# A change to a kernel

A Trainium2 kernel in raw Bass. Each change is traced through the code before it is run; then its result is given, and at the end why.

## The inputs

From the reference program:

~~~python
kernel_name = 'mk_decoder_postln_d2_seqx_r4_54d250'
~~~

The reference program's inputs, by name, type and shape:

~~~text
x: float32 [4, 1024, 256]
ctx_768: float32 [4, 77, 192]
L0_attn_w_attn: float32 [256, 768]
L0_attn_b_attn: float32 [768]
L0_attn_la_attn: float32 [256, 16]
L0_attn_lb_attn: float32 [16, 768]
L0_attn_w_proj: float32 [256, 256]
L0_attn_b_proj: float32 [256]
L0_attn_la_proj: float32 [256, 16]
L0_attn_lb_proj: float32 [16, 256]
L0_attn_kv_scale: float32 []
L0_attn_kv_zero_point: float32 []
L0_xattn_Wq: float32 [256, 256]
L0_xattn_bq: float32 [256]
L0_xattn_Wk: float32 [192, 256]
L0_xattn_bk: float32 [256]
L0_xattn_Wv: float32 [192, 256]
L0_xattn_bv: float32 [256]
L0_xattn_Wo: float32 [256, 256]
L0_xattn_bo: float32 [256]
L0_ffn_w1: float32 [1024, 256]
L0_ffn_conv_w: float32 [1024, 1, 3]
L0_ffn_conv_b: float32 [1024]
L0_ffn_w2: float32 [256, 1024]
L1_attn_A: float32 [64]
L1_attn_B_w: float32 [64, 256]
L1_attn_B_b: float32 [64]
L1_attn_C_w: float32 [256, 64]
L1_attn_C_b: float32 [256]
L1_attn_D_w: float32 [256, 256]
L1_attn_D_b: float32 [256]
L1_xattn_Wq: float32 [256, 1024]
L1_xattn_Wk: float32 [192, 1024]
L1_xattn_Wv: float32 [192, 1024]
L1_xattn_Wo: float32 [1024, 256]
L1_xattn_bo: float32 [256]
L1_ffn_ln1_g: float32 [256]
L1_ffn_ln1_b: float32 [256]
L1_ffn_w1: float32 [1024, 256]
L1_ffn_b1: float32 [1024]
L1_ffn_ln2_g: float32 [1024]
L1_ffn_ln2_b: float32 [1024]
L1_ffn_w2: float32 [256, 1024]
L1_ffn_b2: float32 [256]
~~~

## The kernel

This version passes the check below. Parts that the changes do not touch are left out, as marked.

~~~python
from contextlib import ExitStack
import numpy as np
import concourse.bass as bass
from concourse import mybir
from concourse.alu_op_type import AluOpType as ALU
F32 = mybir.dt.float32
BF16 = mybir.dt.bfloat16
ACT = mybir.ActivationFunctionType
AX = mybir.AxisListType
B, S, D = 4, 1024, 256
P = 128
NT = B * S // P
NC = S // P
KD = D // P
H0, DH0 = 16, 16
NCTX, DC = 77, 192
HID = 1024
KH = HID // P
STATE = 64
RANK = 16
LORA_SCALE = 2.0
SC = H0 * NCTX
VR, VN = 112, SC // 112
BANK = 512
MAGIC = 1.5 * 2.0 ** 23
# ... lines 26 to 28 left out
def landed(i, n):
    return 16 * (i // n + 1)
class Stage:
    def __init__(self, nc, name):
        self.nc, self.name, self.held = nc, name, []
    def sems(self, names):
        got = [self.nc.alloc_semaphore(f"{self.name}_{n}") for n in names.split()]
        self.held += got
        return got
    def slots(self, name, n):
        return self.sems(" ".join(f"{name}{u}" for u in range(n)))
# ... lines 40 to 43 left out
def decoder(nc, A, out):
    V, G, C, T, SP = nc.vector, nc.gpsimd, nc.scalar, nc.tensor, nc.sync
    top = ExitStack()
    def sb(ctx, name, shape, dt=F32):
        return ctx.enter_context(nc.sbuf_tensor(name, shape, dt))
    def ring(ctx, name, n, shape, dt=F32):
        return [sb(ctx, f"{name}{u}", shape, dt) for u in range(n)]
    PS = top.enter_context(nc.psum_tensor("PS", [P, 8 * BANK], F32))
    def bank(i, n=1):
        return PS[:, i * BANK:(i + n) * BANK]
    X = sb(top, "X", [P, NT, D])
# ... lines 55 to 58 left out
    x_rows = A["x"].rearrange("b s d -> (b s) d")
# ... lines 60 to 63 left out
    def row(name):
        return A[name].partition_broadcast(P)
    def transposes(src, dst, n):
        idm = identb if src.dtype == BF16 else ident
        for i in range(n):
            last = T.transpose(dst[:, i * P:(i + 1) * P], src[:, i * P:(i + 1) * P], idm[:, :])
        return last
    class Norm:
        def __init__(self, st, ctx, name, width, n=4):
            self.n, self.k, self.w = n, -(-width // BANK), min(BANK, width)
            self.six = ring(ctx, f"{name}_six", n, [P, 2, 6])
            self.mv, self.ve = ring(ctx, f"{name}_mv", n, [P, 2]), ring(ctx, f"{name}_ve", n, [P, 1])
            self.rs = ring(ctx, f"{name}_rs", n, [P, 1])
            self.stats_done, self.aggr_done, self.ve_done, self.rstd_done = st.sems(
                f"{name}_stats {name}_aggr {name}_ve {name}_rstd")
        def dve_stats(self, i, src):
            six = self.six[i % self.n]
            for h in range(self.k):
                V.bn_stats(six[:, h, :], src[:, h * self.w:(h + 1) * self.w]).then_inc(self.stats_done, 1)
        def dve_moments(self, i):
            u = i % self.n
            V.wait_ge(self.stats_done, self.k * (i + 1))
            V.bn_aggr(self.mv[u][:, :], self.six[u][:, 0:self.k, :].rearrange("p a b -> p (a b)")).then_inc(self.aggr_done, 1)
            V.wait_ge(self.aggr_done, i + 1)
            V.tensor_scalar(self.ve[u][:, :], self.mv[u][:, 1:2], EPS, None, ALU.add).then_inc(self.ve_done, 1)
        def pool_rstd(self, i):
            u = i % self.n
            G.wait_ge(self.ve_done, i + 1)
            G.tensor_tensor(self.rs[u][:, :], self.ve[u][:, :], neghalf[:, :], ALU.pow).then_inc(self.rstd_done, 1)
        def dve_apply(self, i, dst, src):
            u = i % self.n
# ... lines 95 to 102 stand in the diff
        def dve_max(self, i, src):
            V.tensor_reduce(self.amax[i % self.n][:, :], src, AX.X, ALU.max, apply_absolute_value=True).then_inc(self.max_done, 1)
        def dve_clip(self, i):
# ... lines 106 to 111 stand in the diff
            V.reciprocal(self.qs[u][:, :], self.amax[u][:, :]).then_inc(self.inv_done, 1)
        def dve_factor(self, i):
            u = i % self.n
# ... lines 115 to 121 stand in the diff
            return V.tensor_scalar(dst, tmp, MAGIC, None, ALU.subtract)
    st = Stage(nc, "init")
    i_zero, i_ident = st.sems("zero ident")
    def pool_init():
        G.memset(ident[:, :], 0.0).then_inc(i_zero, 1)
        G.wait_ge(i_zero, 1)
        G.affine_select(out=ident[:, :], in_=ident[:, :], compare_op=ALU.not_equal, fill=1.0,
                        base=0, pattern=[[-1, P]], channel_multiplier=1).then_inc(i_ident, 1)
    def dve_init():
        V.memset(ones[:, :], 1.0)
        V.memset(neghalf[:, :], -0.5)
# ... lines 133 to 150 left out
    def project_qkv():
        ctx, st = ExitStack(), Stage(nc, "qkv")
        w, bias = sb(ctx, "wqkv", [P, KD, 3 * D]), sb(ctx, "bqkv", [P, 3 * D])
        la, laT, lb = ring(ctx, "la", 2, [P, KD, RANK]), ring(ctx, "laT", 2, [RANK, D]), ring(ctx, "lb", 2, [RANK, 3 * D])
        xs, xT, kvf = ring(ctx, "xs", 4, [P, D]), ring(ctx, "xT", 4, [P, D]), ring(ctx, "kvf", 4, [P, 2 * D])
        kv_in, lora_in0, lora_in1, bias_in, kv_step, la_turned, la_ready, lora_made, w_ready = st.sems(
# ... lines 157 to 159 left out
        tr, xT_done, mm, y_done, clip_done, round_done, bias_ready = st.sems("tr xT mm y clip round bias_ready")
# ... lines 161 to 163 left out
        def sp():
            SP.dma_start(kvs[:, 0:1], A["L0_attn_kv_scale"].partition_broadcast(P)).then_inc(kv_in, 16)
            SP.dma_start(zp[:, :], A["L0_attn_kv_zero_point"].partition_broadcast(P)).then_inc(kv_in, 16)
            for f, (w_, w_name, la_name, lb_name, n, _) in enumerate(folds):
                SP.dma_start(la[f][:, :, :], A["L0_attn_" + la_name].rearrange("(k p) n -> p k n", p=P)).then_inc(lora_in[f], 16)
                SP.dma_start(lb[f][:, 0:n], A["L0_attn_" + lb_name]).then_inc(lora_in[f], 16)
                SP.dma_start(w_[:, :, :], A["L0_attn_" + w_name].rearrange("(k p) n -> p k n", p=P)).then_inc(lora_in[f], 16)
            SP.dma_start(bias[:, :], row("L0_attn_b_attn")).then_inc(bias_in, 16)
            SP.dma_start(bp[:, :], row("L0_attn_b_proj")).then_inc(bias_in, 16)
            for i in range(NT):
                if i >= 4:
                    SP.wait_ge(tr, i - 3)
                SP.dma_start(xs[i % 4][:, :], x_rows[tokens(i), :]).then_inc(x_in[i % 4], 16)
        def pe():
# ... lines 178 to 182 left out
            for f, (_, _, _, _, n, b0) in enumerate(folds):
                T.wait_ge(la_ready, f + 1)
                for j, (k, c, m) in enumerate(pieces(n)):
                    T.matmul(bank(b0 + j)[:, 0:m], laT[f][:, k * P:(k + 1) * P], lb[f][:, c:c + m],
                             start=True, stop=True).then_inc(lora_made, 1)
            T.wait_ge(w_ready, 6)
            for j in range(NT + 1):
                if j >= 1:
# ... lines 191 to 199 left out
                    last.then_inc(mm, 1)
                if j < NT:
                    T.wait_ge(x_in[j % 4], landed(j, 4))
                    if j >= 4:
                        T.wait_ge(xT_done, j - 3)
                    transposes(xs[j % 4], bank(j % 4), KD).then_inc(tr, 1)
        def act():
# ... lines 207 to 209 left out
            for i in range(NT):
                C.wait_ge(tr, i + 1)
                if i >= 4:
                    C.wait_ge(mm, i - 3)
                C.copy(xT[i % 4][:, :], bank(i % 4)[:, 0:D]).then_inc(xT_done, 1)
        def dve():
# ... lines 216 to 219 left out
            V.tensor_scalar(kvs[:, 2:3], kvs[:, 2:3], MAGIC, MAGIC, ALU.add, ALU.subtract).then_inc(kv_step, 1)
# ... lines 221 to 226 left out
            V.tensor_scalar(bias[:, 0:D], bias[:, 0:D], kvs[:, 0:1], None, ALU.mult).then_inc(bias_ready, 1)
            V.tensor_scalar(bias[:, D:], bias[:, D:], kvs[:, 1:2], zp[:, :], ALU.mult, ALU.add).then_inc(bias_ready, 1)
# ... lines 229 to 235 left out
            for j in range(NT + 2):
                if j >= 2:
                    i = j - 2
                    f = kvf[i % 4]
                    V.wait_ge(clip_done, i + 1)
                    V.tensor_scalar(f[:, :], f[:, :], MAGIC, MAGIC, ALU.add, ALU.subtract).then_inc(round_done, 1)
# ... lines 242 to 244 left out
                if 1 <= j <= NT:
# ... lines 246 to 248 left out
                    V.wait_ge(mm, i + 1)
                    V.scalar_tensor_tensor(pair_view(Q, i), acc[:, 0:D].rearrange("p (h d) -> p h d", d=32), kvs[:, 0:1],
                                           bias[:, 0:D].rearrange("p (h d) -> p h d", d=32), ALU.mult, ALU.add)
                    V.scalar_tensor_tensor(f[:, :], acc[:, D:3 * D], kvs[:, 1:2], bias[:, D:], ALU.mult, ALU.add).then_inc(y_done, 1)
                    V.wait_ge(y_done, i + 1)
                    V.tensor_scalar(f[:, :], f[:, :], 0.0, 255.0, ALU.max, ALU.min).then_inc(clip_done, 1)
# ... lines 255 to 260 left out
    def self_attention():
        ctx, st = ExitStack(), Stage(nc, "attn")
# ... lines 263 to 274 left out
        m_zero, m_made, ready = st.sems("m_zero m_made ready")
        KE_done, vone_done, split, KT_tr, KT_done, QT1_tr, QT1_done, s_done, m_done, neg, QT2_tr, QT2_done = st.sems(
            "KE vone split KT_tr KT QT1_tr QT1 s m neg QT2_tr QT2")
        t_done, e_done, pv_done, OT_done, O_tr, fin = st.sems("t e pv OT O_tr fin")
# ... lines 279 to 285 left out
        def pe():
            def scores(i, j):
                e, at = j // NB, 0
                buf, rows = bank(j % 2), slice(64 * e, 64 * e + 48)
# ... lines 290 to 305 left out
            def by_key(i, j):
                e, at = j % 2, 0
                buf, rows = bank(3 + j % 3), slice(64 * e, 64 * e + 51)
# ... lines 309 to 503 left out
    class Cross:
        def __init__(self, layer):
            self.L = f"L{layer}_xattn_"
            self.narrow = layer == 0
            self.dh = 16 if self.narrow else 64
            self.nblk, self.hb = H0 * self.dh // P, P // self.dh
            self.wdt, self.inner = self.hb * NCTX, H0 * self.dh
            self.meets = [(i, j) for i in range(VN) for j in range(self.nblk)
                          if j * self.wdt < (i + 1) * VR and (j + 1) * self.wdt > i * VR]
            self.ctx = ph = ExitStack()
            L, nblk = self.L, self.nblk
            self.bo, self.hm, self.bcol = sb(ph, L + "bo", [P, D]), sb(ph, L + "hm", [P, self.hb]), sb(ph, L + "bcol", [P, 3, nblk])
            if self.narrow:
                self.KX = sb(ph, L + "KX", [P, nblk, B, self.wdt])
                self.VB = sb(ph, L + "VB", [VR, len(self.meets), B, P])
                self.wq = sb(ph, L + "wq", [P, KD, self.inner])
                self.wo = sb(ph, L + "wo", [P, nblk, D])
            else:
                self.M = sb(ph, L + "M", [P, KD, B, SC])
                self.VW = sb(ph, L + "VW", [VR, VN, B, D])
# ... lines 524 to 542 left out
            ctx_s, wk = sb(pre, L + "ctx", [NCTX, B, DC]), sb(pre, L + "wk", [P, 2, inner])
# ... lines 544 to 727 left out
    def cross_layer0(XQ, RS):
        x = Cross(0)
        x.prepare()
        ctx, st = x.ctx, Stage(nc, "cross0")
        wdt, nblk, bo, bcol = x.wdt, x.nblk, x.bo, x.bcol
        cx, oT = ring(ctx, "cx", 2, [P, D]), ring(ctx, "c_oT", 2, [P, D])
        xT, qT, aT = ring(ctx, "d_xT", 2, [P, D]), ring(ctx, "d_qT", 2, [P, D]), ring(ctx, "d_aT", 2, [P, D])
        xb, s = ring(ctx, "d_xb", 4, [P, D]), ring(ctx, "d_s", 4, [P, SC])
# ... lines 736 to 750 left out
        def on(i):
            return 0 <= i < NT
# ... lines 753 to 757 left out
        def pe():
            tb = bank(3)[:, D:2 * D].bitcast(BF16)
            for j in range(LAST + 1):
# ... lines 761 to 792 left out
                if on(f):
# ... lines 794 to 798 left out
                    transposes(X[:, f, :], bank(3), KD).then_inc(d_tr, 1)
# ... lines 800 to 830 left out
        def dve():
            V.memset(XQ[:, :, :, 0:W:W - 1], 0.0)
            V.memset(RS[:, :, 0:W:W - 1], 0.0)
            for j in range(LAST + 1):
                p, sc, c, q, o = j - 5, j - 4, j - 1, j - 8, j - 6
                if on(p):
                    V.wait_ge(d_exp, p + 1)
                    V.tensor_reduce(den[p % 4][:, :], by_head(s[p % 4][:, :]), AX.X, ALU.add).then_inc(d_den, 1)
# ... lines 839 to 849 left out
                if on(sc):
                    V.wait_ge(d_clip, sc + 1)
                    V.tensor_reduce(mx[sc % 4][:, :], by_head(s[sc % 4][:, :]), AX.X, ALU.max).then_inc(d_mx, 1)
                    V.wait_ge(d_mx, sc + 1)
                    V.tensor_sub(by_head(s[sc % 4][:, :]), by_head(s[sc % 4][:, :]), over_keys(mx[sc % 4])).then_inc(d_sub, 1)
                if on(c):
                    V.wait_ge(c_y, c + 1)
                    nC.dve_stats(c, cx[c % 2])
                    nC.dve_moments(c)
                if on(q):
                    V.wait_ge(d_xn, q + 1)
                    qE.dve_max(q, X[:, q, :])
                    qE.dve_clip(q)
                if on(c):
                    nC.dve_apply(c, X[:, c, :], cx[c % 2][:, :]).then_inc(c_xn, 1)
                if on(q):
                    qE.dve_inverse(q)
                    qE.dve_factor(q)
                    qE.dve_scale(q, et[q % 2][:, :], X[:, q, :])
# ... lines 869 to 871 left out
                    qE.dve_round(q, eq[q % 2][:, :], et[q % 2][:, :]).then_inc(e_xq, 1)
                    V.tensor_copy(dsc[q % 2][:, :], qE.amax[q % 4][:, :].broadcast_to([P, P])).then_inc(e_ds, 1)
                if on(o):
                    V.wait_ge(d_mm, o + 1)
                    V.wait_ge(d_xb, o + 1)
                    V.tensor_add(xb[o % 4][:, :], bank(7)[:, 0:D], xb[o % 4][:, :]).then_inc(d_y, 1)
                    V.wait_ge(d_y, o + 1)
                    nD.dve_stats(o, xb[o % 4])
                    nD.dve_moments(o)
                    nD.dve_apply(o, X[:, o, :], xb[o % 4][:, :]).then_inc(d_xn, 1)
        def act():
            tb = bank(3)[:, D:2 * D].bitcast(BF16)
            for j in range(LAST + 1):
                e, c, sc, f, o, p = j - 9, j - 1, j - 4, j - 3, j - 6, j - 5
                if on(e):
                    at = (e // B) * P + 1
                    C.wait_ge(e_bc, e + 1)
                    C.copy(XQ[:, :, e % B, at:at + P], tb[:, 0:D].rearrange("p (k n) -> p k n", k=KD)).then_inc(e_xqT, 1)
                    C.copy(RS[:, e % B, at:at + P], bank(3)[:, 0:P]).then_inc(e_rsb, 1)
                if on(c):
                    C.wait_ge(c_tr, c + 1)
                    C.copy(oT[c % 2][:, :], bank(7)[:, 0:D]).then_inc(c_oT, 1)
                if on(f):
                    C.wait_ge(d_tr, f + 1)
                    C.copy(xT[f % 2][:, :], bank(3)[:, 0:D]).then_inc(d_xT, 1)
                if on(o):
                    C.wait_ge(d_o, o + 1)
                    C.copy(aT[o % 2][:, :], bank(7)[:, 0:D]).then_inc(d_aT, 1)
                if on(f):
# ... lines 901 to 903 left out
                    for q in range(nblk):
                        last = C.activation(qT[f % 2][:, q * P:(q + 1) * P], bank(3)[:, q * P:(q + 1) * P], ACT.Identity,
                                            bias=bcol[:, 0, q:q + 1], scale=1.0)
# ... lines 907 to 910 left out
                if on(p):
# ... lines 912 to 914 left out
                    C.copy(pT[p % 2][:, :], PS[0:VR, 4 * BANK:4 * BANK + VN * P]).then_inc(d_pT, 1)
        def pool():
            for j in range(LAST + 1):
                p, c, a, f, o = j - 5, j - 1, j, j - 3, j - 6
                if on(p):
                    G.wait_ge(d_rden, p + 1)
                    G.tensor_tensor(by_head(s[p % 4][:, :]), by_head(s[p % 4][:, :]), over_keys(den[p % 4]), ALU.mult).then_inc(d_p, 1)
                if on(a):
                    G.wait_ge(x_in[a % 2], landed(a, 2))
                    G.tensor_tensor(cx[a % 2][:, :], cx[a % 2][:, :], bp[:, :], ALU.add).then_inc(c_xb, 1)
                if on(c):
                    nC.pool_rstd(c)
                if on(f):
                    G.wait_ge(c_xn, f + 1)
                    if f >= 4:
                        G.wait_ge(d_xn, f - 3)
                    G.tensor_tensor(xb[f % 4][:, :], X[:, f, :], bo[:, :], ALU.add).then_inc(d_xb, 1)
                if on(o):
                    nD.pool_rstd(o)
        sp()
        pe()
        dve()
        act()
        pool()
# ... lines 939 to 945 stand in the diff
        def prepare(self):
            name, rows, cols, wT, scale = self.name, self.rows, self.cols, self.wT, self.scale
            kr, kc = rows // P, cols // P
            pre, st = ExitStack(), Stage(nc, name)
            w, wb = sb(pre, name + "_w", [P, kr, cols]), sb(pre, name + "_wb", [P, kr, cols], BF16)
            part, inv = sb(pre, name + "_part", [P, 1]), sb(pre, name + "_inv", [P, 1])
            w_in, summed, total, step, rounded, turned, copied = st.sems("w_in summed total step rounded turned copied")
            def sp():
                SP.dma_start(w[:, :, :], self.dram.rearrange("(k p) n -> p k n", p=P)).then_inc(w_in, 16)
            def dve():
                V.wait_ge(w_in, 16)
                V.tensor_reduce(part[:, :], w[:, :, :], AX.XY, ALU.add, apply_absolute_value=True).then_inc(summed, 1)
                V.wait_ge(total, 1)
                V.tensor_scalar(scale[:, :], bank(0)[:, 0:1], 1.0 / (rows * cols), 1e-5, ALU.mult, ALU.max).then_inc(step, 1)
                V.wait_ge(step, 1)
                V.reciprocal(inv[:, :], scale[:, :]).then_inc(step, 1)
                V.wait_ge(step, 2)
                V.tensor_scalar(w[:, :, :], w[:, :, :], inv[:, :], 1.0, ALU.mult, ALU.min).then_inc(step, 1)
                V.wait_ge(step, 3)
                V.tensor_scalar(w[:, :, :], w[:, :, :], -1.0, MAGIC, ALU.max, ALU.add).then_inc(step, 1)
                V.wait_ge(step, 4)
                V.tensor_scalar(wb[:, :, :], w[:, :, :], MAGIC, None, ALU.subtract).then_inc(rounded, 1)
# ... lines 968 to 974 stand in the diff
                T.wait_ge(rounded, 1)
                for c in range(kc):
                    tb = bank(c % 8).bitcast(BF16)
                    for r in range(kr):
                        last = T.transpose(tb[:, r * P:(r + 1) * P], wb[:, r, c * P:(c + 1) * P], identb[:, :])
                    last.then_inc(turned, 1)
            sp()
            dve()
            pe()
            st.end()
            pre.close()
    class Recurrence:
        def __init__(self, ctx):
            self.ST, self.BU = sb(ctx, "ST", [P, 2, S]), sb(ctx, "BU", [P, 2, S])
            self.aexp, self.bb = sb(ctx, "aexp", [P, 1]), sb(ctx, "bb", [P, 1])
            self.BwT, self.CwT = sb(ctx, "BwT", [P, KD, STATE]), sb(ctx, "CwT", [P, D])
            self.DwT, self.cd = sb(ctx, "DwT", [P, KD, D]), sb(ctx, "cd", [P, D])
            self.zero = sb(ctx, "zero", [P, 1])
        def prepare(self):
# ... lines 994 to 996 left out
            in_, turned = st.sems("in turned")
            def sp():
                for h in range(2):
                    rows = slice(64 * h, 64 * h + 64)
                    SP.dma_start(self.aexp[rows, :], A["L1_attn_A"].rearrange("(n a) -> n a", a=1)).then_inc(in_, 16)
                    SP.dma_start(self.bb[rows, :], A["L1_attn_B_b"].rearrange("(n a) -> n a", a=1)).then_inc(in_, 16)
                    SP.dma_start(cwt[:, :, h, :], A["L1_attn_C_w"].rearrange("(k p) n -> p k n", p=P)).then_inc(in_, 16)
                SP.dma_start(bw[:, :], A["L1_attn_B_w"]).then_inc(in_, 16)
                SP.dma_start(dw[:, :, :], A["L1_attn_D_w"].rearrange("(k p) n -> p k n", p=P)).then_inc(in_, 16)
# ... lines 1006 to 1020 left out
                V.wait_ge(in_, 160)
                V.tensor_add(self.cd[:, :], self.cd[:, :], db[:, :])
                for k in range(KD):
                    V.wait_ge(turned, k + 1)
                    V.tensor_copy(self.BwT[:, k, :], bank(k)[:, 0:STATE])
                    V.tensor_copy(self.CwT[:, k * P:(k + 1) * P], bank(k)[:, P:2 * P])
                    V.tensor_copy(self.DwT[:, k, :], bank(k)[:, 2 * P:4 * P])
            sp()
            pe()
            act()
            dve()
            st.end()
# ... lines 1033 to 1039 stand in the diff
        cw, cb, sc2 = sb(ctx, "f_cw", [P, KH, 3]), sb(ctx, "f_cb", [P, KH]), sb(ctx, "f_sc2", [P, 1])
        HW = P + 2
        h, c0, g = ring(ctx, "f_h", 2, [P, KH, HW]), ring(ctx, "f_c0", 2, [P, KH, P]), ring(ctx, "f_g", 2, [P, KH, P])
        tmp, hq, hqT = ring(ctx, "f_tmp", 2, [P, HID]), ring(ctx, "f_hq", 2, [P, HID], BF16), ring(ctx, "f_hqT", 2, [P, HID], BF16)
        y, xT, ds = ring(ctx, "f_y", 2, [P, D]), ring(ctx, "f_xT", 2, [P, D]), ring(ctx, "f_ds", 4, [P, 1])
        conv_in, conv_ready, f_mm, f_h, f_cm, f_cC, f_cL, f_cR, f_tanh, f_silu = st.sems(
            "conv_in conv_ready mm h cm cC cL cR tanh silu")
        f_gtr, f_hq, f_ds, f_hqtr, f_hqT, f_mm2, f_y, f_xn, f_xtr, f_xT, f_bmm, f_bu, step = st.sems(
            "gtr hq ds hqtr hqT mm2 y xn xtr xT bmm bu step")
        qF, nF = Quant(st, ctx, "qF", least=2e-5), Norm(st, ctx, "nF", D)
        def on(i):
            return 0 <= i < NT
        def sp():
            with nc.allow_non_contiguous_dma("convolution weights"):
                SP.dma_start(cw[:, :, :], A["L0_ffn_conv_w"].rearrange("(j p) a k -> p j (a k)", p=P)).then_inc(conv_in, 16)
                SP.dma_start(cb[:, :], A["L0_ffn_conv_b"].rearrange("(j p) -> p j", p=P)).then_inc(conv_in, 16)
        def rows(i):
            return slice(64 * (i % 2), 64 * (i % 2) + 64)
        def pe():
            for j in range(NT + 3):
                a, c, d = j, j - 2, j - 3
                if on(d):
# ... lines 1062 to 1064 left out
                    transposes(hq[d % 2], bank(6).bitcast(BF16), KH).then_inc(f_hqtr, 1)
                if on(c):
                    T.wait_ge(f_silu, c + 1)
                    if c >= 1:
                        T.wait_ge(qF.scaled_done, c)
                    transposes(g[c % 2][:, :, :].rearrange("p k n -> p (k n)"), bank(4, 2), KH).then_inc(f_gtr, 1)
                if on(d):
# ... lines 1072 to 1074 left out
                    for k in range(KH):
                        last = T.matmul(bank(7)[:, 0:D], hqT[d % 2][:, k * P:(k + 1) * P], w2.wT[:, k, :], start=k == 0, stop=k == KH - 1)
                    last.then_inc(f_mm2, 1)
                if on(a):
# ... lines 1079 to 1082 left out
                    for q in range(KH):
                        at = (q // 3) * BANK + (q % 3) * HW
                        for k in range(KD):
                            last = T.matmul(PS[:, at:at + HW], w1.wT[:, k, q * P:(q + 1) * P],
                                            XQ[:, k, a % B, (a // B) * P:(a // B) * P + HW], start=k == 0, stop=k == KD - 1)
                    last.then_inc(f_mm, 1)
                if on(d):
# ... lines 1090 to 1092 left out
                    transposes(X[:, d, :], bank(3), KD).then_inc(f_xtr, 1)
                    T.wait_ge(f_xT, d + 1)
                    for k in range(KD):
                        last = T.matmul(bank(3)[rows(d), D:D + P], R.BwT[:, k, :], xT[d % 2][:, k * P:(k + 1) * P],
                                        start=k == 0, stop=k == KD - 1)
                    last.then_inc(f_bmm, 1)
        def dve():
            V.wait_ge(conv_in, 32)
            V.tensor_scalar(cw[:, :, :], cw[:, :, :], w1.scale[:, :], None, ALU.mult).then_inc(conv_ready, 1)
            V.tensor_scalar(sc2[:, :], w2.scale[:, :], 0.5, None, ALU.mult).then_inc(conv_ready, 1)
            V.wait_ge(conv_ready, 2)
            def tap(i, k, src, dst):
                for q in range(KH):
                    last = V.scalar_tensor_tensor(dst[i % 2][:, q, :], h[i % 2][:, q, k:k + P], cw[:, q, k:k + 1],
                                                  src[i % 2][:, q, :], ALU.mult, ALU.add)
                return last
            for j in range(NT + 3):
                a, b, c, d = j, j - 1, j - 2, j - 3
                if on(d):
# ... lines 1112 to 1114 left out
                    V.tensor_copy(hqT[d % 2][:, :], bank(6).bitcast(BF16)).then_inc(f_hqT, 1)
                if on(c):
                    V.wait_ge(f_gtr, c + 1)
                    qF.dve_max(c, bank(4, 2))
                if on(d):
                    V.wait_ge(f_mm2, d + 1)
                    V.scalar_tensor_tensor(y[d % 2][:, :], bank(7)[:, 0:D], ds[d % 4][:, :], X[:, d, :], ALU.mult, ALU.add).then_inc(f_y, 1)
# ... lines 1122 to 1126 left out
                if on(d):
                    V.wait_ge(f_y, d + 1)
                    nF.dve_stats(d, y[d % 2])
                if on(c):
                    qF.dve_clip(c)
                if on(d):
                    nF.dve_moments(d)
                if on(c):
                    qF.dve_inverse(c)
# ... lines 1136 to 1138 left out
                if on(d):
                    nF.dve_apply(d, X[:, d, :], y[d % 2][:, :]).then_inc(f_xn, 1)
                if on(c):
                    qF.dve_factor(c)
                    qF.dve_scale(c, tmp[c % 2][:, :], bank(4, 2))
# ... lines 1144 to 1146 left out
                if on(c):
                    if c >= 2:
                        V.wait_ge(f_hqtr, c - 1)
                    qF.dve_round(c, hq[c % 2][:, :], tmp[c % 2][:, :]).then_inc(f_hq, 1)
                if on(b):
                    V.wait_ge(f_tanh, b + 1)
                    gf = g[b % 2][:, :, :].rearrange("p j n -> p (j n)")
                    V.scalar_tensor_tensor(gf, c0[b % 2][:, :, :].rearrange("p j n -> p (j n)"), 1.0, gf, ALU.add, ALU.mult).then_inc(f_silu, 1)
                if on(d):
                    V.wait_ge(f_bmm, d + 1)
                    V.tensor_scalar(R.BU[rows(d), (d % B) // 2, (d // B) * P:(d // B) * P + P], bank(3)[rows(d), D:D + P],
                                    R.bb[rows(d), :], None, ALU.add).then_inc(f_bu, 1)
                if on(a):
                    V.wait_ge(f_mm, a + 1)
                    for q0, k in ((0, 3), (3, 3), (6, 2)):
                        rs = RS[:, a % B, (a // B) * P:(a // B) * P + HW]
                        last = V.tensor_mul(h[a % 2][:, q0:q0 + k, :], bank(q0 // 3)[:, 0:k * HW].rearrange("p (j n) -> p j n", j=k),
                                            rs.unsqueeze(1).broadcast_to([P, k, HW]))
                    last.then_inc(f_h, 1)
                if on(c):
                    V.tensor_scalar(ds[c % 4][:, :], qF.amax[c % 4][:, :], sc2[:, :], None, ALU.mult).then_inc(f_ds, 1)
        def act():
            WIN = S // NT
            def states(t0, t1):
                for t in range(t0, t1):
                    if t % P == 0:
                        C.wait_ge(f_bu, B * (t // P) + B)
                    for n in range(2):
                        if t:
                            C.wait_ge(step, 2 * t - 1 + n)
                        C.activation(R.ST[:, n, t:t + 1], R.ST[:, n, t - 1:t] if t else R.zero[:, :], ACT.Tanh,
                                     bias=R.BU[:, n, t:t + 1], scale=R.aexp[:, :]).then_inc(step, 1)
            for j in range(NT + 8):
# ... lines 1180 to 1182 left out
                if on(b):
                    C.wait_ge(f_cR, b + 1)
                    C.activation(c0[b % 2][:, :, :], g[b % 2][:, :, :], ACT.Tanh, scale=0.5).then_inc(f_tanh, 1)
                if on(w):
                    states(WIN * w + WIN // 2, WIN * w + WIN)
        def pool():
            for j in range(NT + 3):
                b, d = j - 1, j - 3
                if on(b):
# ... lines 1192 to 1196 left out
                    G.tensor_tensor(c0[b % 2][:, :, :], h[b % 2][:, :, 1:P + 1], cw[:, :, 1:2].broadcast_to([P, KH, P]), ALU.mult).then_inc(f_cm, 1)
# ... lines 1198 to 1208 left out
    def cross_layer1(R):
        x = Cross(1)
        x.prepare()
        ctx, st = x.ctx, Stage(nc, "cross1")
        bo = x.bo
        ib, iT = ring(ctx, "i_xb", 2, [P, D]), ring(ctx, "i_xT", 2, [P, D])
        xT, xb, s = ring(ctx, "l_xT", 2, [P, D]), ring(ctx, "l_xb", 4, [P, D]), ring(ctx, "l_s", 4, [P, SC])
        mx, den = ring(ctx, "l_mx", 4, [P, H0]), ring(ctx, "l_den", 4, [P, H0])
        pT = ring(ctx, "l_pT", 2, [VR, VN * P])
        i_tr, i_xT, i_mm, i_xb, i_y, i_xn = st.sems("i_tr i_xT i_mm i_xb i_y i_xn")
        d_tr, d_xT, d_xb, d_sc, d_mx, d_sub, d_exp, d_den, d_rden, d_p, d_ptr, d_pT, d_mm, d_y, d_xn = st.sems(
# ... lines 1220 to 1226 left out
        def on(i):
            return 0 <= i < NT
        def pe():
            for j in range(LAST + 1):
                c, sc, f, o, p = j - 1, j - 4, j - 3, j - 6, j - 5
                if on(c):
# ... lines 1233 to 1236 left out
                    transposes(X[:, c, :], bank(7), KD).then_inc(i_tr, 1)
# ... lines 1238 to 1247 left out
                if on(c):
                    T.wait_ge(i_xT, c + 1)
                    rows = slice(64 * (c % 2), 64 * (c % 2) + 64)
                    for k in range(KD):
                        T.matmul(bank(7)[:, 0:D], iT[c % 2][:, k * P:(k + 1) * P], R.DwT[:, k, :], start=k == 0, stop=False)
                    T.matmul(bank(7)[:, 0:D], R.ST[rows, (c % B) // 2, (c // B) * P:(c // B) * P + P], R.CwT[rows, :],
                             start=False, stop=True).then_inc(i_mm, 1)
                if on(f):
# ... lines 1256 to 1258 left out
                    transposes(X[:, f, :], bank(3), KD).then_inc(d_tr, 1)
# ... lines 1260 to 1276 left out
        def dve():
            for j in range(LAST + 1):
                p, sc, c, o = j - 5, j - 4, j - 1, j - 6
                if on(p):
                    V.wait_ge(d_exp, p + 1)
                    V.tensor_reduce(den[p % 4][:, :], by_head(s[p % 4][:, :]), AX.X, ALU.add).then_inc(d_den, 1)
# ... lines 1283 to 1288 left out
                if on(sc):
                    V.wait_ge(d_sc, sc + 1)
                    V.tensor_reduce(mx[sc % 4][:, :], by_head(PS[:, 0:SC]), AX.X, ALU.max).then_inc(d_mx, 1)
# ... lines 1292 to 1295 left out
                if on(c):
                    V.wait_ge(i_y, c + 1)
                    nI.dve_stats(c, ib[c % 2])
                    nI.dve_moments(c)
                    nI.dve_apply(c, X[:, c, :], ib[c % 2][:, :]).then_inc(i_xn, 1)
                if on(o):
                    V.wait_ge(d_mm, o + 1)
                    V.wait_ge(d_xb, o + 1)
                    V.tensor_add(xb[o % 4][:, :], bank(7)[:, 0:D], xb[o % 4][:, :]).then_inc(d_y, 1)
                    V.wait_ge(d_y, o + 1)
                    nD.dve_stats(o, xb[o % 4])
                    nD.dve_moments(o)
                    nD.dve_apply(o, X[:, o, :], xb[o % 4][:, :]).then_inc(d_xn, 1)
        def act():
            for j in range(LAST + 1):
                c, sc, f, p = j - 1, j - 4, j - 3, j - 5
                if on(c):
                    C.wait_ge(i_tr, c + 1)
                    C.copy(iT[c % 2][:, :], bank(7)[:, 0:D]).then_inc(i_xT, 1)
                if on(f):
# ... lines 1316 to 1318 left out
                    C.copy(xT[f % 2][:, :], bank(3)[:, 0:D]).then_inc(d_xT, 1)
# ... lines 1320 to 1322 left out
                if on(p):
# ... lines 1324 to 1326 left out
                    C.copy(pT[p % 2][:, :], PS[0:VR, 4 * BANK:4 * BANK + VN * P]).then_inc(d_pT, 1)
        def pool():
            for j in range(LAST + 1):
                p, c, a, f, o = j - 5, j - 1, j, j - 3, j - 6
                if on(p):
                    G.wait_ge(d_rden, p + 1)
                    G.tensor_tensor(by_head(s[p % 4][:, :]), by_head(s[p % 4][:, :]), over_keys(den[p % 4]), ALU.mult).then_inc(d_p, 1)
                if on(c):
                    nI.pool_rstd(c)
                if on(a):
                    if a >= 2:
                        G.wait_ge(i_xn, a - 1)
                    G.tensor_tensor(ib[a % 2][:, :], X[:, a, :], R.cd[:, :], ALU.add).then_inc(i_xb, 1)
                if on(f):
# ... lines 1341 to 1343 left out
                    G.tensor_tensor(xb[f % 4][:, :], X[:, f, :], bo[:, :], ALU.add).then_inc(d_xb, 1)
# ... lines 1345 to 1347 left out
        dve()
        act()
        pool()
        st.end()
        ctx.close()
    def ffn1():
        ctx = ExitStack()
        w1, w2 = Ternary(ctx, "j_w1T", A["L1_ffn_w1"], HID, D), Ternary(ctx, "j_w2T", A["L1_ffn_w2"], D, HID)
        w1.prepare()
        w2.prepare()
        st = Stage(nc, "ffn1")
# ... lines 1359 to 1376 stand in the diff
            for d, n in ((g1_, "ln1_g"), (b1_, "ln1_b"), (g2_, "ln2_g"), (b2_, "ln2_b"), (bh, "b1"), (bo, "b2")):
                SP.dma_start(d[:, :], row("L1_ffn_" + n)).then_inc(vec_in, 16)
            for i in range(NT):
                SP.wait_ge(n_xn, i + 1)
                SP.dma_start(out_rows[tokens(i), :], xn[i % 4][:, :]).then_inc(out_st[i % 4], 16)
# ... lines 1382 to 1394 stand in the diff
                    for c in range(2):
                        for k in range(KD):
                            last = T.matmul(bank(1 + 2 * (b % 2) + c), xqT[b % 2][:, k * P:(k + 1) * P],
# ... lines 1398 to 1407 stand in the diff
                    for k in range(KH):
# ... lines 1409 to 1505 stand in the diff
        pe()
        dve()
        act()
        pool()
        st.end()
        ctx.close()
    project_qkv()
    self_attention()
    qkv.close()
    R = Recurrence(mid)
    quant = ExitStack()
    XQ, RS = sb(quant, "XQ", [P, KD, B, W], BF16), sb(quant, "RS", [P, B, W])
# ... lines 1518 to 1525 left out
INPUTS = ["x", "ctx_768", "L0_attn_w_attn", "L0_attn_b_attn", "L0_attn_la_attn", "L0_attn_lb_attn", "L0_attn_w_proj",
          "L0_attn_b_proj", "L0_attn_la_proj", "L0_attn_lb_proj", "L0_attn_kv_scale", "L0_attn_kv_zero_point",
          "L0_xattn_Wq", "L0_xattn_bq", "L0_xattn_Wk", "L0_xattn_bk", "L0_xattn_Wv", "L0_xattn_bv", "L0_xattn_Wo",
          "L0_xattn_bo", "L0_ffn_w1", "L0_ffn_conv_w", "L0_ffn_conv_b", "L0_ffn_w2", "L1_attn_A", "L1_attn_B_w",
# ... lines 1530 to 1547 left out
~~~

## The check

Each version is built for the chip and then run in the instruction-level simulator with its race detector on. The run must end, and the outputs must be finite and agree with the reference within bounds. A version can fail by a data race, a semaphore race, a deadlock, NaN or inf, wrong values, a read of memory that it has not written, or a refusal by the build. The simulator fills memory that was never written with NaN and refuses most reads of bytes that still belong to an earlier tile. The race detector takes semaphore waits and drains, with what follows from them, as order. Queue order serves between TensorE's matmuls and transposes, except in the row-tile case below; on another engine it does not order a compute instruction's write after an earlier compute instruction's read, whatever the distance. It also counts as data races, when nothing orders them, two engines on one PSUM bank and 32-partition quadrant, reads included; two matmuls from different row tiles of one tiling mode into one bank and quadrant; and two Pool instructions in which different Q7 cores both read or both write the same 16 partitions, the cores being counted from each operand's start partition. A wait on an engine's compute instruction covers its earlier compute instructions. Most reads of SBUF or PSUM bytes last written under another tensor's name are refused, padding included.

## Change 1, to the kernel above

~~~diff
--- before.py
+++ after.py
@@ -95,8 +95,8 @@
             V.wait_ge(self.rstd_done, i + 1)
             return V.tensor_scalar(dst, src, self.mv[u][:, 0:1], self.rs[u][:, :], ALU.subtract, ALU.mult)
     class Quant:
-        def __init__(self, st, ctx, name, n=4, least=1e-5):
-            self.n, self.least = n, least
+        def __init__(self, st, ctx, name, n=4, least=1e-5, whole=False):
+            self.n, self.least, self.whole = n, least, whole
             self.amax, self.qs = ring(ctx, f"{name}_amax", n, [P, 1]), ring(ctx, f"{name}_qs", n, [P, 1])
             self.max_done, self.clip_done, self.inv_done, self.qs_done, self.scaled_done = st.sems(
                 f"{name}_max {name}_clip {name}_inv {name}_qs {name}_scaled")
@@ -106,6 +106,10 @@
             a = self.amax[i % self.n][:, :]
             V.wait_ge(self.max_done, i + 1)
             V.tensor_scalar(a, a, self.least, None, ALU.max).then_inc(self.clip_done, 1)
+        def dve_level(self, i):
+            a = self.amax[i % self.n][:, :]
+            V.wait_ge(self.max_done, i + 1)
+            V.tensor_scalar(a, a, self.least, 1.0 / 127.0, ALU.max, ALU.mult).then_inc(self.clip_done, 1)
         def dve_inverse(self, i):
             u = i % self.n
             V.wait_ge(self.clip_done, i + 1)
@@ -115,7 +119,7 @@
             V.wait_ge(self.inv_done, i + 1)
             V.tensor_scalar(self.qs[u][:, :], self.qs[u][:, :], 127.0, None, ALU.mult).then_inc(self.qs_done, 1)
         def dve_scale(self, i, tmp, src):
-            V.wait_ge(self.qs_done, i + 1)
+            V.wait_ge(self.inv_done if self.whole else self.qs_done, i + 1)
             V.tensor_scalar(tmp, src, self.qs[i % self.n][:, :], MAGIC, ALU.mult, ALU.add).then_inc(self.scaled_done, 1)
         def dve_round(self, i, dst, tmp):
             V.wait_ge(self.scaled_done, i + 1)
@@ -939,7 +943,8 @@
         st.end()
         ctx.close()
     class Ternary:
-        def __init__(self, ctx, name, dram, rows, cols):
+        def __init__(self, ctx, name, dram, rows, cols, steps=1.0):
+            self.steps = steps
             self.name, self.dram, self.rows, self.cols = name, dram, rows, cols
             self.wT = sb(ctx, name, [P, cols // P, rows], BF16)
             self.scale = sb(ctx, name + "_scale", [P, 1])
@@ -968,7 +973,7 @@
                 for c in range(kc):
                     V.wait_ge(turned, c + 1)
                     V.tensor_copy(wT[:, c, :], bank(c % 8).bitcast(BF16)[:, 0:rows]).then_inc(copied, 1)
-                V.tensor_scalar(scale[:, :], scale[:, :], 1.0 / 127.0, None, ALU.mult)
+                V.tensor_scalar(scale[:, :], scale[:, :], self.steps, None, ALU.mult)
             def pe():
                 T.wait_ge(summed, 1)
                 T.matmul(bank(0)[:, 0:1], ones[:, :], part[:, :], start=True, stop=True).then_inc(total, 1)
@@ -1033,7 +1038,7 @@
             pre.close()
     def ffn0_and_recurrence(R, XQ, RS):
         ctx = ExitStack()
-        w1, w2 = Ternary(ctx, "f_w1T", A["L0_ffn_w1"], HID, D), Ternary(ctx, "f_w2T", A["L0_ffn_w2"], D, HID)
+        w1, w2 = Ternary(ctx, "f_w1T", A["L0_ffn_w1"], HID, D, 1.0 / 127.0), Ternary(ctx, "f_w2T", A["L0_ffn_w2"], D, HID, 1.0 / 127.0)
         w1.prepare()
         w2.prepare()
         st = Stage(nc, "ffn0")
@@ -1359,18 +1364,20 @@
         g1_, b1_ = sb(ctx, "j_g1", [P, D]), sb(ctx, "j_b1", [P, D])
         g2_, b2_ = sb(ctx, "j_g2", [P, HID]), sb(ctx, "j_b2", [P, HID])
         bh, bo = sb(ctx, "j_bh", [P, HID]), sb(ctx, "j_bo", [P, D])
-        xb, l1 = ring(ctx, "j_xb", 4, [P, D]), ring(ctx, "j_l1", 4, [P, D])
-        ds, ds2 = ring(ctx, "j_ds", 4, [P, 1]), ring(ctx, "j_ds2", 4, [P, 1])
-        tmp, xq, xqT = ring(ctx, "j_tmp", 2, [P, D]), ring(ctx, "j_xq", 2, [P, D], BF16), ring(ctx, "j_xqT", 2, [P, D], BF16)
-        h, tmp2 = ring(ctx, "j_h", 4, [P, HID]), ring(ctx, "j_tmp2", 2, [P, HID])
-        hq, hqT = ring(ctx, "j_hq", 2, [P, HID], BF16), ring(ctx, "j_hqT", 2, [P, HID], BF16)
+        up, down = sb(ctx, "j_up", [P, 1]), sb(ctx, "j_down", [P, 1])
+        xb, l1 = ring(ctx, "j_xb", 6, [P, D]), ring(ctx, "j_l1", 4, [P, D])
+        ds, ds2, nb = ring(ctx, "j_ds", 4, [P, 1]), ring(ctx, "j_ds2", 4, [P, 1]), ring(ctx, "j_nb", 4, [P, 1])
+        t1, xqT = ring(ctx, "j_t1", 2, [P, D]), ring(ctx, "j_xqT", 2, [P, D], BF16)
+        h, hn = ring(ctx, "j_h", 3, [P, HID]), ring(ctx, "j_hn", 3, [P, HID])
+        t2, hqT = ring(ctx, "j_t2", 2, [P, HID]), ring(ctx, "j_hqT", 2, [P, HID], BF16)
         y, xn = ring(ctx, "j_y", 2, [P, D]), ring(ctx, "j_xn", 4, [P, D])
-        vec_in, j_ln, j_lg, j_lb, j_xb, j_xq, j_ds, j_tr, j_xqT, j_mm, j_h, j_gelu = st.sems(
-            "vec_in ln lg lb xb xq ds tr xqT mm h gelu")
-        j_l2, j_l2g, j_l2b, j_hq, j_ds2, j_hqtr, j_hqT, j_mm2, n_y, n_xn = st.sems("l2 l2g l2b hq ds2 hqtr hqT mm2 y xn")
+        vec_in, consts, j_ln, j_lg, j_lb, j_xb, j_ds, j_tr, j_xqT, j_mm, j_h, j_gelu = st.sems(
+            "vec_in consts ln lg lb xb ds tr xqT mm h gelu")
+        j_nb, j_norm, j_l2g, j_l2b, j_t2, j_ds2, j_hqtr, j_hqT, j_mm2, n_y, n_xn = st.sems(
+            "nb norm l2g l2b t2 ds2 hqtr hqT mm2 y xn")
         out_st = st.slots("out_st", 4)
         n1, n2, n3 = Norm(st, ctx, "n1", D), Norm(st, ctx, "n2", HID), Norm(st, ctx, "n3", D)
-        q1, q2 = Quant(st, ctx, "q1"), Quant(st, ctx, "q2")
+        q1, q2 = Quant(st, ctx, "q1", whole=True), Quant(st, ctx, "q2", whole=True)
         def on(i):
             return 0 <= i < NT
         def sp():
@@ -1382,13 +1389,19 @@
             for u in range(4):
                 SP.wait_ge(out_st[u], 16 * (NT // 4))
         def pe():
-            for j in range(NT + 4):
-                b, d = j - 1, j - 3
+            for j in range(NT + 5):
+                b, d = j - 1, j - 4
                 if on(b):
-                    T.wait_ge(j_xq, b + 1)
+                    T.wait_ge(q1.scaled_done, b + 1)
                     if b >= 1:
                         T.wait_ge(j_xqT, b)
-                    transposes(xq[b % 2], bank(0).bitcast(BF16), KD).then_inc(j_tr, 1)
+                    transposes(t1[b % 2], bank(0), KD).then_inc(j_tr, 1)
+                if on(d):
+                    T.wait_ge(j_t2, d + 1)
+                    if d >= 1:
+                        T.wait_ge(j_hqT, d)
+                    transposes(t2[d % 2], bank(5, 2), KH).then_inc(j_hqtr, 1)
+                if on(b):
                     T.wait_ge(j_xqT, b + 1)
                     if b >= 2:
                         T.wait_ge(j_h, b - 1)
@@ -1398,10 +1411,6 @@
                                             w1.wT[:, k, c * BANK:(c + 1) * BANK], start=k == 0, stop=k == KD - 1)
                     last.then_inc(j_mm, 1)
                 if on(d):
-                    T.wait_ge(j_hq, d + 1)
-                    if d >= 2:
-                        T.wait_ge(j_hqT, d - 1)
-                    transposes(hq[d % 2], bank(5 + d % 2).bitcast(BF16), KH).then_inc(j_hqtr, 1)
                     T.wait_ge(j_hqT, d + 1)
                     if d >= 1:
                         T.wait_ge(n_y, d)
@@ -1409,97 +1418,114 @@
                         last = T.matmul(bank(7)[:, 0:D], hqT[d % 2][:, k * P:(k + 1) * P], w2.wT[:, k, :], start=k == 0, stop=k == KH - 1)
                     last.then_inc(j_mm2, 1)
         def dve():
+            V.memset(up[:, :], MAGIC)
+            V.memset(down[:, :], -MAGIC).then_inc(consts, 1)
             V.wait_ge(vec_in, 96)
-            for j in range(NT + 5):
-                a, b, c, d, e = j, j - 1, j - 2, j - 3, j - 4
-                if on(c):
-                    V.wait_ge(j_gelu, c + 1)
-                    n2.dve_stats(c, h[c % 4])
-                    n2.dve_moments(c)
+            for j in range(NT + 6):
+                a, b, c, d, e = j, j - 1, j - 2, j - 4, j - 5
+                if on(b):
+                    V.wait_ge(j_lb, b + 1)
+                    q1.dve_max(b, l1[b % 4][:, :])
                 if on(e):
                     V.wait_ge(j_mm2, e + 1)
                     V.wait_ge(j_xb, e + 1)
                     V.wait_ge(j_ds2, e + 1)
-                    V.scalar_tensor_tensor(y[e % 2][:, :], bank(7)[:, 0:D], ds2[e % 4][:, :], xb[e % 4][:, :], ALU.mult, ALU.add).then_inc(n_y, 1)
+                    V.scalar_tensor_tensor(y[e % 2][:, :], bank(7)[:, 0:D], ds2[e % 4][:, :], xb[e % 6][:, :], ALU.mult, ALU.add).then_inc(n_y, 1)
+                if on(b):
+                    q1.dve_level(b)
+                if on(e):
                     V.wait_ge(n_y, e + 1)
                     n3.dve_stats(e, y[e % 2])
+                if on(b):
+                    q1.dve_inverse(b)
+                if on(e):
                     n3.dve_moments(e)
                 if on(b):
-                    V.wait_ge(j_lb, b + 1)
-                    q1.dve_max(b, l1[b % 4][:, :])
-                    q1.dve_clip(b)
-                    q1.dve_inverse(b)
-                    q1.dve_factor(b)
-                    q1.dve_scale(b, tmp[b % 2][:, :], l1[b % 4][:, :])
                     if b >= 2:
                         V.wait_ge(j_tr, b - 1)
-                    q1.dve_round(b, xq[b % 2][:, :], tmp[b % 2][:, :]).then_inc(j_xq, 1)
+                    q1.dve_scale(b, t1[b % 2][:, :], l1[b % 4][:, :])
                     V.tensor_scalar(ds[b % 4][:, :], q1.amax[b % 4][:, :], w1.scale[:, :], None, ALU.mult).then_inc(j_ds, 1)
-                if on(e):
-                    if e >= 4:
-                        V.wait_ge(out_st[e % 4], landed(e - 4, 4))
-                    n3.dve_apply(e, xn[e % 4][:, :], y[e % 2][:, :]).then_inc(n_xn, 1)
-                if on(c):
-                    n2.dve_apply(c, h[c % 4][:, :], h[c % 4][:, :]).then_inc(j_l2, 1)
                 if on(d):
                     V.wait_ge(j_l2b, d + 1)
-                    q2.dve_max(d, h[d % 4][:, :])
-                    q2.dve_clip(d)
+                    q2.dve_max(d, hn[d % 3][:, :])
+                    q2.dve_level(d)
                     q2.dve_inverse(d)
-                    q2.dve_factor(d)
-                    q2.dve_scale(d, tmp2[d % 2][:, :], h[d % 4][:, :])
-                    if d >= 2:
-                        V.wait_ge(j_hqtr, d - 1)
-                    q2.dve_round(d, hq[d % 2][:, :], tmp2[d % 2][:, :]).then_inc(j_hq, 1)
                     V.tensor_scalar(ds2[d % 4][:, :], q2.amax[d % 4][:, :], w2.scale[:, :], None, ALU.mult).then_inc(j_ds2, 1)
+                if on(c):
+                    V.wait_ge(j_gelu, c + 1)
+                    n2.dve_stats(c, h[c % 3])
+                    n2.dve_moments(c)
                 if on(a):
                     n1.dve_stats(a, X[:, a, :])
                     n1.dve_moments(a)
                 if on(b):
                     V.wait_ge(j_mm, b + 1)
                     V.wait_ge(j_ds, b + 1)
-                    V.scalar_tensor_tensor(h[b % 4][:, :], bank(1 + 2 * (b % 2), 2), ds[b % 4][:, :], bh[:, :], ALU.mult, ALU.add).then_inc(j_h, 1)
+                    if b >= 3:
+                        V.wait_ge(j_norm, b - 2)
+                    V.scalar_tensor_tensor(h[b % 3][:, :], bank(1 + 2 * (b % 2), 2), ds[b % 4][:, :], bh[:, :], ALU.mult, ALU.add).then_inc(j_h, 1)
+                if on(e):
+                    if e >= 4:
+                        V.wait_ge(out_st[e % 4], landed(e - 4, 4))
+                    n3.dve_apply(e, xn[e % 4][:, :], y[e % 2][:, :]).then_inc(n_xn, 1)
                 if on(a):
                     if a >= 4:
                         V.wait_ge(q1.scaled_done, a - 3)
                     n1.dve_apply(a, l1[a % 4][:, :], X[:, a, :]).then_inc(j_ln, 1)
         def act():
-            for j in range(NT + 4):
-                b, d = j - 1, j - 3
+            C.wait_ge(consts, 1)
+            for j in range(NT + 5):
+                b, c, d = j - 1, j - 2, j - 4
+                if on(d):
+                    C.wait_ge(q2.inv_done, d + 1)
+                    if d >= 2:
+                        C.wait_ge(j_hqtr, d - 1)
+                    C.activation(t2[d % 2][:, :], hn[d % 3][:, :], ACT.Identity, bias=up[:, :], scale=q2.qs[d % 4][:, :]).then_inc(j_t2, 1)
                 if on(b):
                     C.wait_ge(j_tr, b + 1)
                     if b >= 2:
                         C.wait_ge(j_mm, b - 1)
-                    C.copy(xqT[b % 2][:, :], bank(0).bitcast(BF16)[:, 0:D]).then_inc(j_xqT, 1)
+                    C.activation(xqT[b % 2][:, :], bank(0)[:, 0:D], ACT.Identity, bias=down[:, :], scale=1.0).then_inc(j_xqT, 1)
+                if on(c):
+                    C.wait_ge(j_nb, c + 1)
+                    if c >= 3:
+                        C.wait_ge(j_t2, c - 2)
+                    C.activation(hn[c % 3][:, :], h[c % 3][:, :], ACT.Identity, bias=nb[c % 4][:, :], scale=n2.rs[c % 4][:, :]).then_inc(j_norm, 1)
                 if on(d):
                     C.wait_ge(j_hqtr, d + 1)
                     if d >= 2:
                         C.wait_ge(j_mm2, d - 1)
-                    C.copy(hqT[d % 2][:, :], bank(5 + d % 2).bitcast(BF16)).then_inc(j_hqT, 1)
+                    C.activation(hqT[d % 2][:, :], bank(5, 2), ACT.Identity, bias=down[:, :], scale=1.0).then_inc(j_hqT, 1)
                 if on(b):
                     C.wait_ge(j_h, b + 1)
-                    C.activation(h[b % 4][:, :], h[b % 4][:, :], ACT.Gelu).then_inc(j_gelu, 1)
+                    C.activation(h[b % 3][:, :], h[b % 3][:, :], ACT.Gelu).then_inc(j_gelu, 1)
         def pool():
             G.wait_ge(vec_in, 96)
-            for j in range(NT + 5):
-                a, b, c, e = j, j - 1, j - 2, j - 4
+            for j in range(NT + 6):
+                a, c, e = j, j - 2, j - 5
                 if on(c):
                     n2.pool_rstd(c)
-                if on(b):
-                    if b >= 4:
-                        G.wait_ge(n_y, b - 3)
-                    G.tensor_tensor(xb[b % 4][:, :], X[:, b, :], bo[:, :], ALU.add).then_inc(j_xb, 1)
+                    G.wait_ge(n2.rstd_done, c + 1)
+                    if c >= 4:
+                        G.wait_ge(j_norm, c - 3)
+                    G.tensor_scalar(nb[c % 4][:, :], n2.mv[c % 4][:, 0:1], n2.rs[c % 4][:, :], -1.0, ALU.mult, ALU.mult).then_inc(j_nb, 1)
                 if on(e):
                     n3.pool_rstd(e)
-                if on(c):
-                    G.wait_ge(j_l2, c + 1)
-                    G.tensor_tensor(h[c % 4][:, :], h[c % 4][:, :], g2_[:, :], ALU.mult).then_inc(j_l2g, 1)
-                    G.wait_ge(j_l2g, c + 1)
-                    G.tensor_tensor(h[c % 4][:, :], h[c % 4][:, :], b2_[:, :], ALU.add).then_inc(j_l2b, 1)
                 if on(a):
                     n1.pool_rstd(a)
+                    if a >= 6:
+                        G.wait_ge(n_y, a - 5)
+                    G.tensor_tensor(xb[a % 6][:, :], X[:, a, :], bo[:, :], ALU.add).then_inc(j_xb, 1)
+                if on(c):
+                    G.wait_ge(j_norm, c + 1)
+                    G.tensor_tensor(hn[c % 3][:, :], hn[c % 3][:, :], g2_[:, :], ALU.mult).then_inc(j_l2g, 1)
+                if on(a):
                     G.wait_ge(j_ln, a + 1)
                     G.tensor_tensor(l1[a % 4][:, :], l1[a % 4][:, :], g1_[:, :], ALU.mult).then_inc(j_lg, 1)
+                if on(c):
+                    G.wait_ge(j_l2g, c + 1)
+                    G.tensor_tensor(hn[c % 3][:, :], hn[c % 3][:, :], b2_[:, :], ALU.add).then_inc(j_l2b, 1)
+                if on(a):
                     G.wait_ge(j_lg, a + 1)
                     G.tensor_tensor(l1[a % 4][:, :], l1[a % 4][:, :], b1_[:, :], ALU.add).then_inc(j_lb, 1)
         sp()
~~~

### Trace

1. The hunks in order.
- `Quant.__init__` gains `whole`.
- `dve_level` is new: clamp and times 1/127 in place on `amax`, incrementing `clip_done`.
- `dve_scale` waits on `inv_done` when `whole`, else on `qs_done`.
- `Ternary` gains `steps`; the final scale multiply uses it. ffn0 passes 1/127, ffn1 keeps 1.0.
- ffn1 buffers: `up`, `down`, `nb`, `t1`, `hn`, `t2` are added; `xb` goes to 6 slots and `h` to 3; `tmp`, `xq`, `tmp2`, `hq` go.
- ffn1 semaphores: `consts`, `j_nb`, `j_norm`, `j_t2` come; `j_xq`, `j_l2`, `j_hq` go.
- `pe`: fp32 transposes into bank 0 and banks 5-6; d becomes j-4.
- `dve`: constants, a new order, no normalisation of h, no q2 scale or round; e becomes j-5.
- `act`: t2, xqT with bias `down`, the h normalisation, hqT with bias `down`, Gelu.
- `pool`: `nb`, `xb` moved to a, g2/b2 now on `hn`.

2. Arithmetic of the scales. `dve_level` leaves amax = max(amax, 1e-5)/127, so `V.reciprocal` gives 127/amax, the factor formerly made by `dve_factor`. `ds` is amax/127 times an unscaled `w1.scale`; likewise `ds2`. For ffn0 `qE` (in `cross_layer0`) and `qF` keep `whole=False`, `dve_clip` and `dve_factor`, and their weights get `1.0 / 127.0`. Does any stage divide twice or not at all? Both stages divide once.

3. Rounding. t1 = l1·qs + MAGIC lies in fp32 near 1.5·2^23, where spacing is 1, so it is already an integer. The Trainium skill's PSUM page says transposes write the input dtype uncast, so an fp32 transpose keeps all bits. `bias=down` with `scale=1.0` then subtracts MAGIC exactly, and integers up to 127 fit bf16. For t2, ScalarE applies scale and bias as a single-rounding fma by the skill's ScalarE page, so only rare ties may differ. `nb` = mean·rs·(-1), and `hn` = rs·h + nb equals (h-mean)·rs. The values agree.

4. Operands and banks. `bias=` and `scale=` are fp32 [P,1] SBUF operands, and Identity with such a bias occurs in `cross_layer0`. The Pool `tensor_scalar` reads SBUF only. Transposes of t1 fill 256 columns of bank 0; those of t2 fill 1024 columns, four per bank in 5 and 6, none straddling. mm uses banks 1-2 or 3-4, mm2 uses 7. `ident` serves fp32 sources. Are `up` and `down` written before ACT reads them? `consts` hangs on the second memset, whose wait covers the first; `C.wait_ge(consts, 1)` heads `act`.

5. PSUM reuse. Bank 0: `T.wait_ge(j_xqT, b)` means reads 0..b-1 are done. Banks 5-6, now single-buffered: `T.wait_ge(j_hqT, d)` was tightened to match. At d=1 it needs one hqT, exactly the previous read. Banks 1-4: at b=2, `j_h` ≥ 1 covers h(0). Bank 7: `n_y` ≥ d. No two engines meet on one bank.

6. t1 and the DVE side of q1. At b=2, `j_tr` ≥ 1 says transpose 0 has read t1[0]. PE waits `q1.scaled_done` ≥ b+1. qs[b%4] rewritten at b=4 (j=5): scale(0) was waited for by `q1.scaled_done` ≥ 1 at a=4 (j=4). l1[a%4] at a=4 uses the same wait; Pool's writes precede it through `j_lb`. `ds` slots are reused after many self-waits such as `max_done`, and a wait covers earlier DVE instructions.

7. h with three slots. At b=3, DVE waits `j_norm` ≥ 1, so ACT has read h[0] in norm(0). norm(0) waited for `j_nb`, which follows `ve_done`, hence the stats of h(0), hence Gelu(0). At b=31, `j_norm` ≥ 29 covers norm(28), slot 1. That chain also orders ACT's norm after its own Gelu.

8. hn with three slots. norm(3) waits `j_t2` ≥ 1: t2(0) is complete, and t2(0) followed `q2.inv_done` ≥ 1, which follows `dve_max(0)`, which follows `j_l2b` ≥ 1. All readers and writers of the slot are behind it. Pool's in-place g2 multiply waits `j_norm`, and b2 waits `j_l2g`.

9. The removed `n2.dve_apply` took a wait on `n2.rstd_done` with it. Can DVE overwrite `n2.ve` or `n2.mv` while Pool reads? At j=6, moments(4) reuses slot 0. At j=5, b=4, DVE had waited `j_norm` ≥ 2, so norm(1) and nb(0), nb(1) are done; Pool's nb waits `rstd_done` after reading `ve`. Safe.

10. `n2.rs` and `nb` are now read by ACT. `pool_rstd(4)` writes rs[0] before `G.wait_ge(j_norm, 1)` in its own iteration, so that wait comes too late for rs. Earlier, though, Pool passed `G.wait_ge(j_norm, c + 1)` with c=3, that is `j_norm` ≥ 4, so norm(0) has read rs[0] and nb[0]. The hazard is absent. `q2.qs[d%4]` at d=4: DVE waits `j_l2b` ≥ 5, behind norm(4), which waited `j_t2` ≥ 2, beyond t2(0).

11. t2, hqT, xqT and xb. t2(2) waits `j_hqtr` ≥ 1; hqT(2) waits `j_mm2` ≥ 1; xqT(2) waits `j_mm` ≥ 1. xb(6) waits `n_y` ≥ 1, and y(0) is the reader of slot 0. y[e%2] is rewritten after stats waits of e-1, which cover apply(e-2). xn keeps its `out_st` wait.

12. Deadlock, middle trip j=10 (a=10, b=9, c=8, d=6, e=5).
- DVE begins with `j_lb` ≥ 10 from Pool's trip 9. That needs norm(7), on ACT's trip 9, behind t2(5) (inv_done from DVE trip 9) and xqT(8) (scaled on DVE trip 9). All are issued before DVE's trip 10.
- In trip 10 DVE issues scale(9), then waits `j_l2b` ≥ 7 from Pool's trip 8 and issues inverse(6), which frees t2(6).
- `j_gelu` ≥ 9 comes from ACT's trip 9 end, needing h(8) of DVE's trip 9 and hqT(5).
- `j_mm` ≥ 10: PE does tr(9), then waits t2(6), already freed, then xqT(9).
- n3 apply(5) needs Pool past nb(8), which needs n2 moments(8), issued earlier in this trip.
- n1 apply(10) needs rstd(10), next on Pool apart from nothing blocked.
- ACT's norm(8) needs nb(8), available before hqT(6).
No cycle.

13. First and last trips. At j=0 only n1, xb and Pool's g1 and b1 steps on `l1` run; at j=1 b=0 has no slot waits. PE and ACT end at j=36, with d=31 reached at j=35; DVE and Pool end at j=37, with e=31 at j=36. Every awaited count is reached: `n_xn` 32 for SP.

14. Semaphores. Each new one has one incrementing engine and monotone waits. `qs_done` and `q2.scaled_done` in ffn1 are neither incremented nor awaited. Space grows by about 5 KiB per partition, small against the limit.

15. Weighing. No fault is left. The riskiest access is Pool's rewrite of `n2.rs` ahead of its own trip's `j_norm` wait; it closes through `G.wait_ge(j_norm, c + 1)` of the preceding trip. The next is the three-slot `h`, closed by `V.wait_ge(j_norm, b - 2)`. `st.end` is left out, so stage boundaries rest on unseen lines that the diff does not change. The forecast is a pass.

Verdict before the run: it passes the check (chance of passing: 88 in 100).

### Result

The version passed the check. It also gave the right result on a Trainium2 chip.

## Why change 1 passed

A near version deadlocked:

~~~text
DeadlockException: Deadlock detected!
simulate(): machine quiescent with 19 timeline(s) still parked — deadlock:
  core 0 I-28197: parked on SemWait { wait: SyncWait { sync_type: semaphore, id: 122, ant_name: Some("ffn1_xn"), wait_mode: sem_ge_imm, wait_value: Some(1), wait_reg: None }, receive_overhead_ns: 0 }
  core 0 I-28320: parked on SemWait { wait: SyncWait { sync_type: semaphore, id: 143, ant_name: Some("ffn1_q1_scaled"), wait_mode: sem_ge_imm, wait_value: Some(5), wait_reg: None }, receive_overhead_ns: 12 }
[cut]
~~~

From that version to this one:

~~~diff
--- before.py
+++ after.py
@@ -1366,5 +1366,5 @@
         bh, bo = sb(ctx, "j_bh", [P, HID]), sb(ctx, "j_bo", [P, D])
         up, down = sb(ctx, "j_up", [P, 1]), sb(ctx, "j_down", [P, 1])
-        xb, l1 = ring(ctx, "j_xb", 4, [P, D]), ring(ctx, "j_l1", 4, [P, D])
+        xb, l1 = ring(ctx, "j_xb", 6, [P, D]), ring(ctx, "j_l1", 4, [P, D])
         ds, ds2, nb = ring(ctx, "j_ds", 4, [P, 1]), ring(ctx, "j_ds2", 4, [P, 1]), ring(ctx, "j_nb", 4, [P, 1])
         t1, xqT = ring(ctx, "j_t1", 2, [P, D]), ring(ctx, "j_xqT", 2, [P, D], BF16)
@@ -1431,5 +1431,5 @@
                     V.wait_ge(j_xb, e + 1)
                     V.wait_ge(j_ds2, e + 1)
-                    V.scalar_tensor_tensor(y[e % 2][:, :], bank(7)[:, 0:D], ds2[e % 4][:, :], xb[e % 4][:, :], ALU.mult, ALU.add).then_inc(n_y, 1)
+                    V.scalar_tensor_tensor(y[e % 2][:, :], bank(7)[:, 0:D], ds2[e % 4][:, :], xb[e % 6][:, :], ALU.mult, ALU.add).then_inc(n_y, 1)
                 if on(b):
                     q1.dve_level(b)
@@ -1514,7 +1514,7 @@
                 if on(a):
                     n1.pool_rstd(a)
-                    if a >= 4:
-                        G.wait_ge(n_y, a - 3)
-                    G.tensor_tensor(xb[a % 4][:, :], X[:, a, :], bo[:, :], ALU.add).then_inc(j_xb, 1)
+                    if a >= 6:
+                        G.wait_ge(n_y, a - 5)
+                    G.tensor_tensor(xb[a % 6][:, :], X[:, a, :], bo[:, :], ALU.add).then_inc(j_xb, 1)
                 if on(c):
                     G.wait_ge(j_norm, c + 1)
~~~

The easiest place to break is the slot wait Pool meets before it finishes `l1`. In the near version, with four `xb` slots, trip 4 runs `pool_rstd(4)` and then `G.wait_ge(n_y, 1)`. The increment comes from y(0), which DVE issues at trip 5 because `e = j - 5`. DVE's trip 5 opens with `V.wait_ge(j_lb, 5)`. The fifth `j_lb` is Pool's b1 add of a=4, later in the same Pool trip 4. Pool and DVE therefore wait on each other for ever.

The message fits: I-28320 is likely PE's `T.wait_ge(q1.scaled_done, b + 1)` with b=4, whose scale(4) also lies in DVE's trip 5; I-28197 is likely SP's `n_xn` wait for the first output. The two printed waits are victims; the Pool and DVE waits are not in the uncut lines.

With six slots, `G.wait_ge(n_y, a - 5)` in Pool's trip a needs y(a-6), issued in DVE's trip a-1. That trip's `j_lb` wait needs only Pool's trip a-2. At a=6 this means y(0), DVE trip 5 and Pool trip 4, all earlier. The rule comes from the code: engine queues run in order, so a wait must not need an increment that the partner has queued behind its own wait on something the first engine issues later.

The trace in hindsight. The forecast was right. Step 12 decided it: its trip j=10 recounts correctly, with `j_lb` ≥ 10 from Pool's trip 9, `j_l2b` ≥ 7 from trip 8 and `j_gelu` ≥ 9 from ACT's trip 9. It left out Pool's own `n_y` wait, the edge on which the near version hung: in that trip `n_y` ≥ 5 needs y(4), issued in DVE's trip 9. Step 11 treated that wait only as slot protection. The pass settles the absence of a cycle, and that the space growth of about 5 KiB fits. Steps 9 and 10 hold by recount. Stage boundaries through `st.end` rested on left-out lines, as the trace said.

To carry over. When a change delays a consumer by a trip and moves a producer earlier, recount the ring depth: run the first trip whose slot wait fires, and check that the awaited increment is not queued behind something that the waiting engine issues later.
